# A change to a kernel

A Trainium2 kernel in raw Bass. Each change is traced through the code before it is run; then its result is given, and at the end why.

## The inputs

From the reference program:

~~~python
kernel_name = 'mk_conv_seq_d2_conv_nchw256_r2_c8f706'
~~~

The reference program's inputs, by name, type and shape:

~~~text
x: float32 [4, 128, 32, 32]
L0_conv_tm1_w: float32 [4, 128, 3, 3]
L0_conv_tm1_b: float32 [4]
L0_conv_tr1_w: float32 [2, 128, 3, 3]
L0_conv_tr1_b: float32 [2]
L0_conv_dcn1_w: float32 [128, 128, 3, 3]
L0_conv_bn1_g: float32 [128]
L0_conv_bn1_b: float32 [128]
L0_conv_tm2_w: float32 [4, 128, 3, 3]
L0_conv_tm2_b: float32 [4]
L0_conv_tr2_w: float32 [2, 128, 3, 3]
L0_conv_tr2_b: float32 [2]
L0_conv_dcn2_w: float32 [128, 128, 3, 3]
L0_conv_bn2_g: float32 [128]
L0_conv_bn2_b: float32 [128]
L1_conv_wq: float32 [16, 128]
L1_conv_bq: float32 [16]
L1_conv_wk: float32 [16, 128]
L1_conv_bk: float32 [16]
L1_conv_wv: float32 [128, 128]
L1_conv_bv: float32 [128]
L1_conv_gamma: float32 []
~~~

## The kernel

This version passes the check below. Parts that the changes do not touch are left out, as marked.

~~~python
import concourse.bass as bass
from concourse import mybir
from contextlib import ExitStack
def deform_resblock_attention(nc, x, tm_w, tm_b, tr_w, tr_b, dcn_w, bn_g, bn_b,
                              wq, bq, wk, bk, wv, bv, gamma, out, tables):
    f32, i32, bf16 = mybir.dt.float32, mybir.dt.int32, mybir.dt.bfloat16
    ALU, ACT, AX = mybir.AluOpType, mybir.ActivationFunctionType, mybir.AxisListType
    N, C, H, W = x.shape
    HW = H * W
    PIX = N * HW
    P = 128
    assert N * W == P and C == P
# ... lines 13 to 15 left out
    BANK = 512
    TS = HW // P
    TROWS = P // W
    GTILES = BANK // P
    IGROUPS = TS // GTILES
    GROUPS = N * IGROUPS
    GT = TAPS * GTILES
    ITILES = IGROUPS * GT
    TILES = GROUPS * GT
    DENSE_FROM = TAPS // 2
    DENSE = [2] * GROUPS
    MOST = max(DENSE)
    GATHER = [[k for k in range(TAPS) if not DENSE_FROM <= k < DENSE_FROM + d] for d in DENSE]
    STEPS = [len(taps) for taps in GATHER]
    FIRST = [sum(STEPS[:g]) for g in range(GROUPS + 1)]
    BLOCKS = [(g, s) for g in range(GROUPS) for s in range(STEPS[g])]
    NB = len(BLOCKS)
# ... lines 33 to 39 stand in the diff
    ST_RING = 6
    SEL_RING = 3
    PARTS = 3
    HK = PARTS * W
    ROUND = 12582912.0
    REACH = P - W
    BN_EPS = 1e-5
    D = wq.shape[0]
    LAYERS = 2
    BV = LAYERS * NOFF
    GAM = BV + C
    ROWLEN = GAM + 1
    Q_PARTS = "hhmmhl"
    K_PARTS = "hmhmlh"
    STACK = len(Q_PARTS) * D
    KROWS = STACK + 3
    PART_AT = {part: i * 2 * D for i, part in enumerate("hml")}
    COPIES = len(PART_AT)
    assert COPIES * 2 * D == STACK
    with ExitStack() as ctx:
        def sb(name, shape, dt=f32):
            return ctx.enter_context(nc.sbuf_tensor(name, shape, dt))
        def sem(name):
            return ctx.enter_context(nc.semaphore(name))
        X = sb("X", [P, PIX])
        A = [sb(f"A{l}", [P, PIX]) for l in range(LAYERS)]
# ... lines 66 to 93 left out
        HS = sb("HS", [HK, 2, MOST, 2, BANK], bf16)
        SEL = sb("SEL", [P, QT + 1, P], bf16)
        ST = sb("ST", [P, ST_RING, BANK])
        CTD = sb("CTD", [P, BANK])
        V = sb("V", [P, V_RING, GTILES, C])
        U = sb("U", [P, V_RING, GTILES, C])
        CT = sb("CT", [P, 2, BANK])
# ... lines 101 to 105 left out
        stats = sb("stats", [P, GROUPS, 6])
# ... lines 107 to 118 left out
        qk_T = sb("qk_T", [P, STACK])
        pick = sb("pick", [STACK, 2, STACK], bf16)
        wv_T = sb("wv_T", [P, C])
        cols_row = sb("cols_row", [1, 3, STACK])
        cols = sb("cols", [STACK, 3])
        nmax = sb("nmax", [P, N, TS])
        nmax_r = sb("nmax_r", [P, 2, TS])
        nmax_p = sb("nmax_p", [P, 2, 3, TS], bf16)
        einv = sb("einv", [P, N, TS])
        stacks = sb("stacks", [P, N, 2, HW], bf16)
        yT = ST[:, 0:2, :].rearrange("p r (t c) -> p (r t) c", c=C)
        dcn_nat = [A[1][:, l * C * TAPS:(l + 1) * C * TAPS] for l in range(LAYERS)]
        stack_words = stacks[:].rearrange("p n b k -> p (n b k)").bitcast(f32)
        off_nat = [A[1][0:NOFF, LAYERS * C * TAPS:(LAYERS + 1) * C * TAPS], stack_words[0:NOFF, 0:C * TAPS]]
        stack_tail = stack_words[:, C * TAPS:]
        HX = stack_tail[:, 0:2 * BANK].rearrange("p (r k) -> p r k", r=2)
        HATS = MOST * GTILES * 2 * W
        hatf, hatr = [stack_tail[:, 2 * BANK + j * HATS:2 * BANK + (j + 1) * HATS]
                      .rearrange("p (t a w) -> p t a w", a=2, w=W) for j in range(2)]
        F = A[1]
        probs = A[0][:].rearrange("p (r k) -> p r k", r=4)
        PRING = 4
        qk32 = XT[0:STACK, 0:TS, :].rearrange("p t k -> p (t k)")
        resid = XT[0:STACK, TS:2 * TS, :].rearrange("p t k -> p (t k)")
        pieces = XT[0:STACK, 2 * TS:2 * TS + TS // 2, :].rearrange("p t k -> p (t k)").bitcast(bf16)
        gflat = G[:].rearrange("p a b c -> p (a b c)")
        vT = gflat[:, 0:N * TS * (C + 1)].rearrange("p (n t c) -> p n t c", n=N, t=TS)
        parts = gflat[0:STACK, 5 * HW:5 * HW + HW // 2].bitcast(bf16)
        OUT = gflat[:, 6 * HW:7 * HW].rearrange("p (b k) -> p b k", b=2)
        seli = gflat[:, 0:(QT + 1) * P].bitcast(i32).rearrange("p (q j) -> p q j", j=P)
        bank = [ctx.enter_context(nc.psum_tensor(f"bank{i}", [P, BANK], f32))[:] for i in range(2)]
        pair = [ctx.enter_context(nc.psum_tensor(f"pair{i}", [P, 2 * BANK], f32)) for i in range(3)]
        bank += [pair[2][:, 0:BANK], pair[2][:, BANK:2 * BANK]]
        out_acc = bank[0:3]
# ... lines 153 to 156 left out
        conv_acc = pair[0][:, 0:BANK]
        dense_acc = pair[0][:, BANK:2 * BANK]
        hat_acc = pair[1][:, 0:BANK]
        job_acc = pair[1][:, BANK:2 * BANK]
# ... lines 161 to 203 left out
        misc_free = sem("misc_free")
        first_v = sem("first_v")
# ... lines 206 to 210 left out
        stack_first = sem("stack_first")
        pick_ready = sem("pick_ready")
        keymax_full = sem("keymax_full")
        keymax_free = sem("keymax_free")
        score_full = sem("score_full")
        max_split = sem("max_split")
        stack_full = sem("stack_full")
        expd = sem("expd")
        weighed = sem("weighed")
# ... lines 220 to 246 left out
        AHEAD = 2
        TURN_AT = {n: 2 + 2 * (n - AHEAD) for n in range(AHEAD, N)}
        SUMS_AT = {n: TURN_AT[N - 1] + 2 + 3 * (n - AHEAD) for n in range(AHEAD, N)}
        TURN_FIRST = {at: n for n, at in TURN_AT.items()}
        TURN_SECOND = {at + 1: n for n, at in TURN_AT.items()}
        PRODUCTS = {at: n for n, at in SUMS_AT.items()}
        SUM_X = {at + 1: n for n, at in SUMS_AT.items()}
        SUM_Y = {at + 2: n for n, at in SUMS_AT.items()}
        RELU = {at - 2: n for n, at in TURN_AT.items()}
        POSITIONS = max(SUM_Y) + 1
        WEIGHTS = {6: 1, POSITIONS + 1: 2, POSITIONS + 3: 3}
# ... lines 258 to 264 stand in the diff
            for at, count in enumerate(ROWS[g]):
                done = sum(ROWS[g][:at])
                USED[FIRST[g] - (g > 0) + at] = [(g, y) for y in range(done, done + count)]
        TAP_DONE = {i: (g, y // QT) for i, rows in USED.items() for g, y in rows if y % QT == QT - 1}
        def hat_op(i):
            g, s = BLOCKS[i]
            if g + 1 == GROUPS:
                return None
            return ({2: ("turn", 0), 3: ("spread", 0), 4: ("turn", 1), 6: ("spread", 1)} if g == 0 else
                    {0: ("turn", 0), 2: ("spread", 0), 4: ("turn", 1), 6: ("spread", 1)}).get(s)
        def hats_step(i):
            if i < 2:
                return 1, {0: "split", 1: "last"}[i]
            g, s = BLOCKS[i]
            if g + 2 >= GROUPS:
                return None, None
            return g + 2, {2: "first", 4: "split", 6: "last"}.get(s)
        def casts_step(i):
            if i < 2:
                return 1, {0: "top", 1: "middle"}[i]
            g, s = BLOCKS[i]
            if g + 2 >= GROUPS:
# ... lines 287 to 293 stand in the diff
            return (hat_acc if n < AHEAD else job_acc)[:, 0:TS * TAPS * NOFF]
        def setup_acc(i):
            return pair[0][:, BANK:2 * BANK] if i < 4 else job_acc
        def block_tile(i):
            g, s = BLOCKS[i]
# ... lines 299 to 316 stand in the diff
        def slot_max(n, step):
            return SLOT_MAX[n].get(step, ())
        def misc_jobs(n, step):
            return [job for job in MISC[n].get(step, ()) if job[1] < N]
        LAST_JOBS = [("y", N - 1, half) for half in range(2)]
# ... lines 322 to 360 stand in the diff
            def load_image(n):
                sp.dma_start(X[:, n * HW:(n + 1) * HW], x[n].rearrange("c h w -> c (h w)")).then_inc(x_in[n], 16)
            def load_dcn(m):
                sp.dma_start(dcn_nat[m][:], dcn_w[m].rearrange("o c i j -> o (c i j)")).then_inc(dcnw_in[m], 16)
            def write_table(l, n):
                sp.wait_ge(xt_dve, l * N + n + 1)
                sp.wait_ge(xt_act, l * N + n + 1)
                for s, (dy, dx) in enumerate(CORNERS):
                    first = TABLE_AT[n] + W + 1 - (dy * W + dx)
                    sp.dma_start(tables[min(n, 1)][first:first + HW, s * C:(s + 1) * C].rearrange("(t p) c -> p t c", p=P),
                                 XT[:, n * TS:(n + 1) * TS, :]).then_inc(table_out[l][n], 16)
# ... lines 372 to 404 left out
            for n in range(N):
                for half in range(2):
                    sp.wait_ge(out_ready, n * 2 + half + 1)
                    sp.dma_start(out[n].rearrange("c h w -> c (h w)")[:, half * BANK:(half + 1) * BANK],
# ... lines 409 to 412 left out
        def _(pool):
# ... lines 414 to 432 left out
            for j, held in enumerate((Q_PARTS, K_PARTS)):
                for b, part in enumerate(held):
                    at = PART_AT[part] + j * D
                    last = pool.tensor_copy(pick[:, j, b * D:(b + 1) * D], identb[0:STACK, at:at + D])
            last.then_inc(pick_ready, 1)
            for l in range(LAYERS):
                pool.wait_ge(fill_out, 16 * FILLS)
                for i, (g, s) in enumerate(BLOCKS):
# ... lines 441 to 446 left out
                    for r in range(GTILES):
# ... lines 448 to 450 left out
                        at = block_tile(i) + r
                        pool.indirect_dma_start(
                            G[:, i % UNITS, r, :], None, tables[min(n, 1)][:, :],
                            bass.IndirectOffsetOnAxis(rowi[:, at:at + 1], 0)) \
                            .then_inc(gathered[i % UNITS][r], 16)
            pool.wait_ge(turned_cp[1], NB)
            pool.memset(stacks[STACK:KROWS, :, 0, :], 1.0).then_inc(ones_ready, 1)
            pool.wait_ge(ones_ready, 1)
            pool.memset(vT[:, :, :, C:C + 1], 1.0).then_inc(ones_ready, 1)
            pool.wait_ge(ones_ready, 2)
        @block.scalar
        def _(act):
# ... lines 463 to 468 left out
            for l in range(LAYERS):
                def relu_input(n):
                    if l:
                        own = slice(n * HW, (n + 1) * HW)
                        act.activation(XN[1][:, own], A[0][:, own], ACT.Relu, bias=bn_shift,
                                       scale=bn_scale).then_inc(xn_ready, 1)
                def z_copy(n):
                    act.wait_ge(z_pe, l * N + n + 1)
                    act.copy(ZS[:].rearrange("p x t j -> p t x j"),
                             z_acc(n).rearrange("p (t x j) -> p t x j", t=TS, x=KH)).then_inc(z_act, 1)
                def u_copy(n):
                    act.wait_ge(u_pe, l * N + n + 1)
                    act.copy(US[:].rearrange("p t y j -> p (t y j)"), u_acc).then_inc(u_act, 1)
                def xt_copy(n):
# ... lines 483 to 485 left out
                    act.copy(XT[:, n * TS + 4:(n + 1) * TS, :], turn_acc(n, 1)[:]).then_inc(xt_act, 1)
                def setup(i):
                    act.wait_ge(setup_pe, i + 1)
                    if i == 0:
                        act.copy(off_T[0][:], setup_acc(i)[:, 0:TAPS * NOFF])
                        act.copy(rowb[:, 0:NOFF], setup_acc(i)[:, 128:128 + NOFF])
                    elif i < 7:
                        m, third = divmod(i - 1, 3)
                        k0, k1 = (0, 4, 8, 9)[third:third + 2]
                        act.copy(dcn_T[m][:, k0:k1, :].rearrange("p k o -> p (k o)"), setup_acc(i)[:, 0:(k1 - k0) * P])
                    else:
                        act.copy(off_T[1][:], setup_acc(i)[:, 0:TAPS * NOFF])
                        act.copy(rowb[:, NOFF:ROWLEN], setup_acc(i)[:, 128:128 + ROWLEN - NOFF])
                        act.copy(wv_T[:], setup_acc(i)[:, 384:512])
                        act.copy(cols[:], setup_acc(i)[0:STACK, 60:63])
                        for j in range(2):
                            at = 320 + j * 32
                            act.copy(qk_T[:].rearrange("p (c j d) -> p c j d", j=2, d=D)[:, :, j, :],
                                     setup_acc(i)[:, at:at + D].unsqueeze(1).broadcast_to([P, COPIES, D]))
                    act.drain().then_inc(setup_cp, 1)
                if l:
                    act.wait_ge(norm_ready, 1)
                    act.wait_ge(acc_cp[0], GROUPS)
# ... lines 509 to 535 left out
                def hats_top(g):
# ... lines 537 to 540 left out
                    act.copy(HP[:, g % 2, 0:tiles, :, 0, :].rearrange("p t a w -> p (t a) w"),
                             hatf[:, 0:tiles].rearrange("p t a w -> p (t a) w")).then_inc(hats_high[l], 1)
                def hats_middle(g):
                    act.wait_ge(hats_rest[l], g + 1)
                    tiles = DENSE[g] * GTILES
                    act.copy(HP[:, g % 2, 0:tiles, :, 1, :].rearrange("p t a w -> p (t a) w"),
                             hatr[:, 0:tiles].rearrange("p t a w -> p (t a) w")).then_inc(hats_mid[l], 1)
                def hats_copy(g, j):
                    act.wait_ge(hats_turned[l], TAP0[g] + j + 1)
                    act.copy(HS[:, g % 2, j, :, :].rearrange("q a p -> q (a p)"),
                             hat_acc.bitcast(bf16)[0:HK, :]).then_inc(hs_ready[l], 1)
                def column_copy(g, j):
# ... lines 553 to 556 left out
                    act.copy(HX[:, d % 2, :], hat_acc).then_inc(hx_ready[l], 1)
                def dense_copy(g, j):
# ... lines 559 to 562 left out
                    act.copy(CTD[:], dense_acc).then_inc(dense_cp[l], 1)
                def group_copy(g):
                    act.wait_ge(conv_mm[l], FIRST[g + 1])
                    act.copy(A[l][:, g * BANK:(g + 1) * BANK], conv_acc).then_inc(acc_cp[l], 1)
# ... lines 567 to 576 left out
                for i, (g, s) in enumerate(BLOCKS):
# ... lines 578 to 580 left out
                    act.copy(CT[:, i % 2, :], turn_bank).then_inc(turned_cp[l], 1)
                    if i + 3 < NB:
                        if BLOCKS[i + 3][1] == 0 and BLOCKS[i + 3][0] % IGROUPS == 0:
                            act.wait_ge(wgt_ready, l * N + BLOCKS[i + 3][0] // IGROUPS + 1)
                        scale(i + 3, range(0, GTILES // 2))
                    if i and hat_op(i - 1):
                        what, j = hat_op(i - 1)
                        (hats_copy if what == "turn" else column_copy)(BLOCKS[i - 1][0] + 1, j)
# ... lines 589 to 594 left out
                    made, what = casts_step(i)
                    if what == "top":
                        hats_top(made)
                    if what == "middle":
# ... lines 599 to 609 left out
                group_copy(GROUPS - 1)
                act.wait_ge(var_ready, l + 1)
                act.sqrt(root, veps).then_inc(root_ready, 1)
            act.activation(warm[:], ones[:, 0:1], ACT.Exp)
            act.wait_ge(norm_ready, 2)
            def relu(n):
                for half in range(2):
                    own = slice(n * HW + half * BANK, n * HW + (half + 1) * BANK)
                    act.wait_ge(res_add, 2 * n + half + 1)
                    act.activation(F[:, own], F[:, own], ACT.Relu, bias=bn_shift).then_inc(f_ready, 1)
            def cols_of(half):
                return slice(half * BANK, (half + 1) * BANK) if half is not None else slice(0, HW)
            def misc_copy(job):
                what, n, half = job
                if what == "p":
# ... lines 625 to 627 left out
                    act.activation(qk32[:, cols_of(half)], job_bank(job)[0:STACK], ACT.Identity,
                                   bias=cols[:, 0:1]).then_inc(qk_cp, 1)
                    if n:
                        act.wait_ge(qk_cp, 2 * n + half + 1)
                        act.sem_inc(misc_free, 1)
                if what in "qk" and (n or what == "q"):
                    act.wait_ge(misc_full, JOB[job] + 1)
                    act.copy(stacks[0:STACK, n, "qk".index(what), cols_of(half)],
                             job_bank(job)[0:STACK]).then_inc(stack_ready, 1)
                    if n:
                        act.wait_ge(stack_ready, 2 + 4 * (n - 1) + 2 * "qk".index(what) + half + 1)
                        act.sem_inc(misc_free, 1)
            def high(n, half=None):
                act.wait_ge(qk_cp, 2 * n + (half if half is not None else 1) + 1)
                if n:
                    act.wait_ge(pieces_ready, piece_no(n - 1, 1) + 1)
                act.copy(parts[:, cols_of(half)], qk32[:, cols_of(half)]).then_inc(part_cast, 1)
# ... lines 645 to 654 stand in the diff
                    act.wait_ge(misc_full, JOB["y", n - 1, 1] + 1)
                for t in range(YD, TS):
# ... lines 657 to 672 stand in the diff
                high(0, half)
            for half in range(2):
                middle(0, half)
            for half in range(2):
                misc_copy(("q", 0, half))
            relu(1)
# ... lines 679 to 699 stand in the diff
                    for job in misc_jobs(n, step):
                        misc_copy(job)
                    if n + 1 < N and step == SPLIT + 1:
                        rows_copy(n + 1)
                    high_at, middle_at = (4, 5) if n == 0 else (1, 3)
                    if n + 2 < N and step == high_at:
                        high(n + 2)
                    if n + 2 < N and step == middle_at:
                        middle(n + 2)
                    if n + 1 < N and step == TS - 1:
                        exps(n + 1, 0)
# ... lines 711 to 714 left out
        def _(dve):
            steps = [0]
            def step(instruction):
                steps[0] += 1
                instruction.then_inc(dve_step, 1)
                dve.wait_ge(dve_step, steps[0])
# ... lines 721 to 734 left out
            def tile_range(n0, n1):
                return slice(n0 * ITILES, n1 * ITILES)
            def positions(n0, n1):
                tiles = tile_range(n0, n1)
                off = OFT[:, n0:n1, :, :].rearrange("p n t j -> p j (n t)")
                cur = slice(n0 * TS, n1 * TS)
# ... lines 741 to 743 left out
                dve.tensor_tensor(rowpos[:, :, 0, cur], base[:, :, cur], off[:, 0:4:2], ALU.subtract)
                dve.tensor_copy(rowpos[:, :, 1, cur], base[:, :, cur])
                step(dve.tensor_tensor(rowpos[:, :, 2, cur], base[:, :, cur], off[:, 0:4:2], ALU.add))
                for a in range(2):
# ... lines 748 to 751 left out
                    dve.tensor_tensor(dst[:, 0], src, cross, ALU.subtract)
# ... lines 753 to 755 left out
            def sample_rows(n0, n1):
# ... lines 757 to 762 left out
                for n in range(n0, n1):
                    own = tile_range(n, n + 1)
                    last = dve.tensor_scalar(rowi[:, own], rowf[:, own], float(TABLE_AT[n] + W + 1), None, ALU.add)
                last.then_inc(rows_ready, 1)
            def bilinear_weights(n):
                tiles = tile_range(n, n + 1)
                step(dve.tensor_tensor(dist[:, 0], pos[:, :, tiles], low[:, :, tiles], ALU.subtract))
# ... lines 770 to 779 left out
            for l in range(LAYERS):
# ... lines 781 to 803 left out
                positions(1, AHEAD)
                sample_rows(1, AHEAD)
                dve.wait_ge(wgt_ready, l * N + 1)
                def corner_sums(i):
                    for r in range(GTILES):
                        tile = block_tile(i) + r
                        dve.wait_ge(gathered[i % UNITS][r], gathers(l, i))
                        dve.wait_ge(scaled[l], GTILES * i + r + 1)
                        for corner_no, to in ((1, V), (2, U)):
                            last = dve.scalar_tensor_tensor(
                                to[:, i % V_RING, r, :], G[:, i % UNITS, r, corner_no * C:(corner_no + 1) * C],
# ... lines 815 to 821 stand in the diff
                def hats_first(g):
                    tiles = DENSE[g] * GTILES
                    at = g * GT + DENSE_FROM * GTILES
                    hat2 = hatf[:, 0:tiles].rearrange("p t a w -> p (t a) w")
                    step(dve.tensor_tensor(
                        hatf[:, 0:tiles],
                        pos[:, :, at:at + tiles].rearrange("p a t -> p t a").unsqueeze(3)
                        .broadcast_to([P, tiles, 2, W]),
                        grid_w[:].unsqueeze(1).unsqueeze(1).broadcast_to([P, tiles, 2, W]), ALU.subtract))
                    step(dve.scalar_tensor_tensor(hat2, hat2, -1.0, hat2, ALU.mult, ALU.max))
                    dve.tensor_scalar(hat2, hat2, 1.0, -1.0, ALU.min, ALU.add).then_inc(hats_full[l], 1)
                def hats_split(g):
# ... lines 834 to 836 left out
                    dve.tensor_tensor(hatr[:, 0:tiles].rearrange("p t a w -> p (t a) w"),
                                      hatf[:, 0:tiles].rearrange("p t a w -> p (t a) w"),
                                      HP[:, g % 2, 0:tiles, :, 0, :].rearrange("p t a w -> p (t a) w"),
                                      ALU.subtract).then_inc(hats_rest[l], 1)
                def hats_last(g):
# ... lines 842 to 844 left out
                    dve.tensor_tensor(HP[:, g % 2, 0:tiles, :, 2, :].rearrange("p t a w -> p (t a) w"),
                                      hatr[:, 0:tiles].rearrange("p t a w -> p (t a) w"),
                                      HP[:, g % 2, 0:tiles, :, 1, :].rearrange("p t a w -> p (t a) w"),
                                      ALU.subtract).then_inc(hats_ready[l], 1)
# ... lines 849 to 857 left out
                def group_stats(g):
                    dve.wait_ge(acc_cp[l], g + 1)
                    dve.bn_stats(stats[:, g, :], A[l][:, g * BANK:(g + 1) * BANK]).then_inc(acc_stats[l], 1)
# ... lines 861 to 869 left out
                for i, (g, s) in enumerate(BLOCKS):
# ... lines 871 to 873 left out
                    if more:
                        if BLOCKS[i + 2][1] == 0 and BLOCKS[i + 2][0] % IGROUPS == 0:
                            dve.wait_ge(wgt_ready, l * N + BLOCKS[i + 2][0] // IGROUPS + 1)
# ... lines 877 to 881 left out
                    made, what = hats_step(i)
                    if what == "first":
                        hats_first(made)
                    if what == "split":
                        hats_split(made)
                    if what == "last":
# ... lines 888 to 898 left out
                group_stats(GROUPS - 1)
                dve.wait_ge(acc_stats[l], GROUPS)
# ... lines 901 to 912 left out
                dve.tensor_tensor(bn_shift, bn[l][:, 1:2], mscale, ALU.subtract).then_inc(norm_ready, 1)
            dve.wait_ge(norm_ready, LAYERS)
            dve.wait_ge(acc_cp[1], GROUPS)
            def add_residual(n):
                for half in range(2):
                    own = slice(n * HW + half * BANK, n * HW + (half + 1) * BANK)
                    dve.scalar_tensor_tensor(F[:, own], F[:, own], bn_scale, X[:, own], ALU.mult,
                                             ALU.add).then_inc(res_add, 1)
            def cols_of(half):
                return slice(half * BANK, (half + 1) * BANK) if half is not None else slice(0, HW)
            def take_high(n, half=None):
                at = cols_of(half)
                dve.wait_ge(part_cast, cast_no(n, half or 0) + 1)
                dve.scalar_tensor_tensor(resid[:, at], parts[:, at], cols[:, 1:2], qk32[:, at],
                                         ALU.mult, ALU.add).then_inc(resid_ready, 1)
            def take_middle(n, half=None):
                at = cols_of(half)
                dve.wait_ge(part_cast, cast_no(n, 2 + half if half is not None else 1) + 1)
                if n:
                    dve.wait_ge(misc_full, JOB["k", n - 1, 1] + 1)
                dve.scalar_tensor_tensor(pieces[:, at], parts[:, at], cols[:, 2:3], resid[:, at],
                                         ALU.mult, ALU.add).then_inc(pieces_ready, 1)
            def first_stack(half):
                dve.wait_ge(misc_full, JOB["k", 0, half] + 1)
                dve.tensor_copy(stacks[0:STACK, 0, 1, cols_of(half)],
                                job_bank(("k", 0, half))[0:STACK]).then_inc(stack_first, 1)
            def key_max(n, t):
# ... lines 940 to 956 stand in the diff
                    tiles = min(3, TS - t)
                    sums = out_acc[t // 3][:, 0:tiles * (C + 1)].rearrange("p (t c) -> p t c", c=C + 1)[:, :, C]
                    dve.reciprocal(einv[:, n, t:t + tiles], sums).then_inc(einv_ready, 1)
                dve.wait_ge(einv_ready, 3 * (n + 1))
                for t in range(YD):
                    dve.tensor_scalar(yT[:, t, :], out_tile(t)[:, 0:C], einv[:, n, t:t + 1], None,
                                      ALU.mult).then_inc(y_ready, 1)
            def misc_copy(job):
                what, n, half = job
                if what == "v":
                    dve.wait_ge(misc_full, JOB[job] + 1)
                    dve.tensor_tensor(vT[:, n, 4 * half:4 * half + 4, 0:C],
                                      job_bank(job).rearrange("p (t c) -> p t c", c=C),
                                      rowb[:, BV:BV + C].unsqueeze(1).broadcast_to([P, 4, C]),
                                      ALU.add).then_inc(misc_free if n else first_v, 1)
                if what == "y":
# ... lines 973 to 975 left out
                    dve.scalar_tensor_tensor(OUT[:, half, :], job_bank(job), rowb[:, GAM:GAM + 1],
                                             F[:, n * HW + half * BANK:n * HW + (half + 1) * BANK],
                                             ALU.mult, ALU.add).then_inc(out_ready, 1)
                    dve.wait_ge(out_ready, 2 * n + half + 1)
                    dve.sem_inc(misc_free, 1)
            add_residual(0)
            add_residual(1)
            for half in range(2):
                take_high(0, half)
            for half in range(2):
# ... lines 986 to 1010 stand in the diff
                        split_max(n + 1)
                    for job in misc_jobs(n, at):
                        misc_copy(job)
                    high_at, middle_at = (4, 5) if n == 0 else (2, 4)
                    if n + 2 < N and at == high_at:
                        take_high(n + 2)
                    if n + 2 < N and at == middle_at:
                        take_middle(n + 2)
                    if n + 3 < N and at == 4:
                        add_residual(n + 3)
            normalise(N - 1)
            for job in LAST_JOBS:
                misc_copy(job)
        @block.tensor
        def _(pe):
# ... lines 1026 to 1035 left out
            for l in range(LAYERS):
                def turn_input(n, half):
                    if n >= AHEAD:
                        if half:
                            pe.wait_ge(xt_dve, l * N + n + 1)
                        elif n > AHEAD:
                            pe.wait_ge(xt_act, l * N + n)
                    elif l * N + n:
# ... lines 1044 to 1052 left out
                def products(n, half):
                    if half == 0:
# ... lines 1055 to 1059 left out
                        elif n > AHEAD:
                            pe.wait_ge(off_ready, l * N + n)
                        elif l and n == 0:
# ... lines 1063 to 1085 left out
                def setup(i):
# ... lines 1087 to 1101 left out
                    elif i < SETUPS - 1:
                        m, third = divmod(i - 1, 3)
# ... lines 1104 to 1106 left out
                    else:
                        pe.wait_ge(small_in, 16 * SMALL)
                        pe.wait_ge(consts_dve, 2 + MASKS)
                        for j in range(3):
                            pe.matmul(setup_acc(i)[0:STACK, 60 + j:61 + j], cols_row[:, j, :], ones[:, 0:1],
# ... lines 1112 to 1133 left out
                    turn_input(0, 1)
                    products(0, 0)
                    products(0, 1)
                    sum_x(0)
                    sum_y(0)
                for n in range(1, AHEAD):
                    image_in(n)
                    turn_input(n, 0)
                    turn_input(n, 1)
                    products(n, 0)
                    products(n, 1)
# ... lines 1145 to 1151 stand in the diff
                        pe.wait_ge(corner[l], GTILES * (i + 1))
                    if i:
                        pe.wait_ge(turned_cp[l], i)
                    for r in range(GTILES):
                        to = turn_bank[:, r * P:(r + 1) * P]
                        last = pe.matmul(to, V[:, i % V_RING, r, :], ident, start=True, stop=by_dve, is_transpose=True)
                        if not by_dve:
                            last = pe.matmul(to, U[:, i % V_RING, r, :], ident, start=False, stop=True,
                                             is_transpose=True)
                    last.then_inc(turned[l], 1)
                def turn_hats(g, j):
# ... lines 1163 to 1179 left out
                def spread_rows(g, y):
                    j, t = divmod(y, QT)
# ... lines 1182 to 1187 left out
                def use_dense(g, y):
                    j, t = divmod(y, QT)
# ... lines 1190 to 1203 left out
                def conv(i):
                    g, s = BLOCKS[i]
# ... lines 1206 to 1208 left out
                    pe.matmul(conv_acc, dcn_T[l][:, GATHER[g][s], :], CT[:, i % 2, :], start=(s == 0),
                              stop=(s == STEPS[g] - 1)).then_inc(conv_mm[l], 1)
# ... lines 1211 to 1226 left out
                for i, (g, s) in enumerate(BLOCKS):
# ... lines 1228 to 1249 left out
                    if hat_op(i):
                        what, j = hat_op(i)
                        (turn_hats if what == "turn" else spread_columns)(g + 1, j)
# ... lines 1253 to 1257 left out
            pe.wait_ge(acc_cp[1], GROUPS)
            pe.wait_ge(identb_ready, 1)
            def misc_job(job):
                what, n, half = job
                to = job_bank(job)
                if misc_uses(job) > 0:
                    pe.wait_ge(misc_free, misc_uses(job))
                if what == "p":
                    if n == 1:
                        if half == 0:
                            pe.wait_ge(stack_ready, 2)
                        else:
                            pe.wait_ge(stack_first, 2)
                    pe.wait_ge(f_ready, 2 * n + half + 1)
                    last = pe.matmul(to[0:STACK], qk_T[:], F[:, n * HW + half * BANK:n * HW + (half + 1) * BANK],
                                     start=True, stop=True)
                elif what in "qk":
                    pe.wait_ge(pieces_ready, piece_no(n, half) + 1)
                    last = pe.matmul(to[0:STACK], pick[:, "qk".index(what), :],
                                     pieces[:, half * BANK:(half + 1) * BANK], start=True, stop=True)
                elif what == "v":
                    for j in range(4):
                        at = n * HW + (4 * half + j) * P
                        last = pe.matmul(to[:, j * P:(j + 1) * P], F[:, at:at + P], wv_T[:], start=True, stop=True)
                else:
                    pe.wait_ge(y_ready, n * YD + min(4 * half + 4, YD))
                    if half:
                        pe.wait_ge(y_act, (n + 1) * (TS - YD))
                    last = transposes(to, [yT[:, 4 * half + j, :] for j in range(4)])
                last.then_inc(misc_full, 1)
            def key_scores(n, t):
                if t == 0:
# ... lines 1290 to 1353 stand in the diff
            warm_up(3, misc[:])
            pe.wait_ge(pick_ready, 1)
            for job in FIRST_JOBS[4:]:
                misc_job(job)
            key_scores(0, 0)
            key_scores(0, 1)
# ... lines 1360 to 1397 stand in the diff
                        key_scores(n + 1, t)
                    for job in jobs:
                        misc_job(job)
            for job in LAST_JOBS:
                misc_job(job)
_LAYER = ['tm{}_w', 'tm{}_b', 'tr{}_w', 'tr{}_b', 'dcn{}_w', 'bn{}_g', 'bn{}_b']
_ATTN = ['wq', 'bq', 'wk', 'bk', 'wv', 'bv', 'gamma']
def kernel(**inputs):
    import numpy as _np
    import concourse.bacc as _bacc
    from concourse import mybir as _mybir
# ... lines 1409 to 1427 left out
~~~

## The check

Each version is built for the chip and then run in the instruction-level simulator with its race detector on. The run must end, and the outputs must be finite and agree with the reference within bounds. A version can fail by a data race, a semaphore race, a deadlock, NaN or inf, wrong values, a read of memory that it has not written, or a refusal by the build. The simulator fills memory that was never written with NaN and refuses most reads of bytes that still belong to an earlier tile.

## Change 1, to the kernel above

~~~diff
--- before.py
+++ after.py
@@ -33,7 +33,7 @@
     TAP0 = [sum(DENSE[:g]) for g in range(GROUPS + 1)]
     NT = TAP0[GROUPS]
     QT = TS
-    ADD_STEPS = (1, 3, 5)
+    ADD_STEPS = [(1, 3, 5)] * (GROUPS - 1) + [tuple(range(STEPS[GROUPS - 1]))]
     CORNERS = [(0, 0), (0, 1), (1, 0), (1, 1)]
     UNITS = 4
     V_RING = 4
@@ -258,7 +258,7 @@
         LATE_SETUP = {POSITIONS + 1 + i: 4 + i for i in range(4)}
         SETUPS = 8
         assert POSITIONS < FIRST[3] and max(WEIGHTS) + 3 < FIRST[4]
-        ROWS = [[2, 3, 3, 3, 3, 2] if g == 0 else [2, 2, 2, 2, 3, 3, 2] for g in range(GROUPS)]
+        ROWS = [[2, 3, 3, 3, 3, 2]] + [[2, 2, 2, 2, 3, 3, 2]] * (GROUPS - 2) + [[3, 3, 2, 3, 3, 2]]
         USED = {}
         for g in range(GROUPS):
             assert sum(ROWS[g]) == QT * DENSE[g]
@@ -287,7 +287,7 @@
                 return None, None
             return g + 2, {3: "top", 5: "middle"}.get(s)
         def added(i):
-            return sum(s in ADD_STEPS for g, s in BLOCKS[:i])
+            return sum(s in ADD_STEPS[g] for g, s in BLOCKS[:i])
         def turn_acc(n, half):
             return xt_acc[half] if n < AHEAD else job_acc
         def z_acc(n):
@@ -299,18 +299,17 @@
             return g * GT + GATHER[g][s] * GTILES
         def gathers(l, i):
             return 16 * (l * len(range(i % UNITS, NB, UNITS)) + i // UNITS + 1)
-        HALVES = 2 * TS
         FIRST_JOBS = [("p", 0, 0), ("p", 0, 1), ("v", 0, 0), ("v", 0, 1),
                       ("q", 0, 0), ("k", 0, 0), ("q", 0, 1), ("k", 0, 1)]
         START_JOBS = [("p", 1, 0), ("p", 1, 1)]
-        MISC = {0: {0: (("q", 1, 0), ("q", 1, 1)), 1: (("k", 1, 0), ("k", 1, 1)), 2: (("p", 2, 0),),
+        MISC = {0: {0: (("q", 1, 0), ("q", 1, 1), ("k", 1, 0)), 1: (("k", 1, 1),), 2: (("p", 2, 0),),
                     3: (("p", 2, 1),), 4: (("v", 1, 0),), 5: (("v", 1, 1),),
                     6: (("q", 2, 0), ("q", 2, 1)), 7: (("k", 2, 0), ("k", 2, 1))}}
         for n in range(1, N):
             MISC[n] = {0: (("p", n + 2, 0), ("p", n + 2, 1)), 1: (("v", n + 1, 0),), 2: (("v", n + 1, 1),),
                        3: (("y", n - 1, 0),), 4: (("y", n - 1, 1),), 5: (("q", n + 2, 0), ("q", n + 2, 1)),
                        6: (("k", n + 2, 0), ("k", n + 2, 1))}
-        SLOT_MAX = [{2: (0, 1), 3: (2, 3), 4: (4, 5), 5: (6, 7)},
+        SLOT_MAX = [{1: (0,), 2: (1, 2), 3: (3,), 4: (4, 5), 5: (6, 7)},
                     {0: (0,), 1: (1, 2), 2: (3,), 3: (4, 5), 4: (6,), 5: (7,)},
                     {0: (0, 1), 1: (2, 3), 2: (4,), 3: (5,), 4: (6,), 5: (7,)}, {}]
         SPLIT = 5
@@ -322,39 +321,35 @@
         JOBS = FIRST_JOBS + START_JOBS + [j for n in range(N) for step in range(TS) for j in misc_jobs(n, step)] \
             + LAST_JOBS
         JOB = {job: i for i, job in enumerate(JOBS)}
-        TWO_BANKS = 6
         OWN_BANK = {("q", 0, 0): pair[0][:, 0:BANK], ("k", 0, 0): pair[0][:, BANK:2 * BANK],
                     ("q", 0, 1): out_acc[2][:]}
         for half in range(2):
             OWN_BANK["p", 0, half] = pair[1][:, half * BANK:(half + 1) * BANK]
             OWN_BANK["v", 0, half] = out_acc[half][:]
-        for what in "pqk":
-            OWN_BANK[what, 1, 0] = out_acc[2][:]
+        OWN_BANK["p", 1, 0] = out_acc[2][:]
+        for half in range(2):
+            OWN_BANK["q", 1, half] = pair[0][:, half * BANK:(half + 1) * BANK]
         OWN_BANK["y", N - 1, 1] = pair[1][:, 0:BANK]
         def job_bank(job):
             return OWN_BANK[job] if job in OWN_BANK else misc[:]
         def misc_uses(job):
             uses = JOB[job] - len(FIRST_JOBS)
-            return uses - 1 if uses < TWO_BANKS or job == LAST_JOBS[1] else uses
-        def pass_no(n, j):
-            return j if n == 0 else HALVES + (n - 1) * TS + j
+            if job[:2] == ("q", 1):
+                return 0
+            if job == ("k", 1, 0):
+                return len(START_JOBS)
+            return uses - 1 if job in START_JOBS or job == LAST_JOBS[1] else uses
         def cast_no(n, i):
             return i if n == 0 else 4 + 2 * (n - 1) + i
         def piece_no(n, i=0):
             return i if n == 0 else n + 1
         def max_no(n, t):
-            return (t if t < 4 else t + 1) if n == 0 else TS + 2 + (n - 1) * (TS + 1) + t
-        def rows_no(n, half):
-            return 5 * half + 4 if n == 0 else max_no(n, TS)
-        def prob_slot(n, j):
-            if n == 0:
-                return probs[:, j % HALVES // 2 % PRING, j % 2 * BANK:(j % 2 + 1) * BANK]
-            return probs[:, ((n - 1) * TS + j) % PRING, :]
+            return n * (TS + 1) + t
         YD = 2 * 3
         def out_tile(t):
             return out_acc[t // 3][:, (t % 3) * (C + 1):(t % 3 + 1) * (C + 1)]
         def keymax_pair(n, t):
-            return pair[t % 2 if n == 0 and t < 4 else 0]
+            return pair[t % 2 if n == 0 else 0]
         block = ctx.enter_context(nc.Block())
         @block.sync
         def _(sp):
@@ -645,10 +640,9 @@
             def middle(n, half=None):
                 act.wait_ge(resid_ready, piece_no(n, half) + 1)
                 act.copy(parts[:, cols_of(half)], resid[:, cols_of(half)]).then_inc(part_cast, 1)
-            def rows_copy(n, half=None):
-                act.wait_ge(keymax_full, rows_no(n, half) + 1)
-                act.copy(stacks[STACK:KROWS, n, 1, cols_of(half)], pair[0][STACK:KROWS, cols_of(half)]) \
-                    .then_inc(stack_full, 1)
+            def rows_copy(n):
+                act.wait_ge(keymax_full, max_no(n, TS) + 1)
+                act.copy(stacks[STACK:KROWS, n, 1, :], pair[0][STACK:KROWS, :]).then_inc(stack_full, 1)
             def normalise(n):
                 act.wait_ge(einv_ready, 3 * (n + 1))
                 if n:
@@ -657,16 +651,11 @@
                     act.activation(yT[:, t, :], out_tile(t)[:, 0:C], ACT.Copy,
                                    scale=einv[:, n, t:t + 1]).then_inc(y_act, 1)
             def exps(n, j):
-                i = pass_no(n, j)
+                i = n * TS + j
                 act.wait_ge(score_full, i + 1)
-                if n == 0:
-                    if j >= TS:
-                        act.wait_ge(weighed, j - TS + 1)
-                    act.activation(prob_slot(0, j), pair[1][:, j % 2 * BANK:(j % 2 + 1) * BANK],
-                                   ACT.Exp).then_inc(expd, 1)
-                else:
-                    act.wait_ge(weighed, i - PRING + 1 if n > 1 or j >= PRING else TS + 2 * j + 2)
-                    act.activation(prob_slot(n, j), pair[1][:], ACT.Exp).then_inc(expd, 1)
+                if i >= PRING:
+                    act.wait_ge(weighed, i - PRING + 1)
+                act.activation(probs[:, i % PRING, :], pair[1][:], ACT.Exp).then_inc(expd, 1)
             relu(0)
             for half in range(2):
                 misc_copy(("p", 0, half))
@@ -679,21 +668,14 @@
             for job in START_JOBS:
                 misc_copy(job)
             high(1)
-            rows_copy(0, 0)
+            rows_copy(0)
             exps(0, 0)
+            middle(1)
             for n in range(N):
                 for step in range(TS):
                     if n and step == 0:
                         normalise(n - 1)
-                    if n == 0:
-                        exps(0, 2 * step + 1)
-                        if step == 0:
-                            middle(1)
-                        if step + 1 < TS:
-                            exps(0, 2 * step + 2)
-                        if step == 1:
-                            rows_copy(0, 1)
-                    elif step + 1 < TS:
+                    if step + 1 < TS:
                         exps(n, step + 1)
                     if n == 0 and step == 0:
                         relu(2)
@@ -815,7 +797,7 @@
                                 wgt[:, tile:tile + 1, corner_no], to[:, i % V_RING, r, :], ALU.mult, ALU.add)
                         last.then_inc(corner[l], 1)
                 def add_halves(i):
-                    if BLOCKS[i][1] in ADD_STEPS:
+                    if BLOCKS[i][1] in ADD_STEPS[BLOCKS[i][0]]:
                         dve.wait_ge(corner[l], GTILES * (i + 1))
                         dve.tensor_tensor(V[:, i % V_RING], V[:, i % V_RING], U[:, i % V_RING], ALU.add) \
                             .then_inc(halves_added[l], 1)
@@ -940,17 +922,16 @@
                 dve.wait_ge(keymax_full, max_no(n, t) + 1)
                 dve.tensor_reduce(nmax[:, n, t:t + 1], keymax_pair(n, t)[:], axis=AX.X, op=ALU.max,
                                   negate=True).then_inc(keymax_free, 1)
-            def split_max(n, half=None):
-                own = slice(half * 4, half * 4 + 4) if half is not None else slice(0, TS)
-                dve.wait_ge(keymax_free, n * TS + own.stop)
+            def split_max(n):
+                dve.wait_ge(keymax_free, n * TS + TS)
                 b = n % 2
-                step(dve.tensor_copy(nmax_p[:, b, 0, own], nmax[:, n, own]))
-                step(dve.tensor_tensor(nmax_r[:, b, own], nmax[:, n, own], nmax_p[:, b, 0, own], ALU.subtract))
-                step(dve.tensor_copy(nmax_p[:, b, 1, own], nmax_r[:, b, own]))
-                dve.tensor_tensor(nmax_p[:, b, 2, own], nmax_r[:, b, own], nmax_p[:, b, 1, own],
+                step(dve.tensor_copy(nmax_p[:, b, 0, :], nmax[:, n, :]))
+                step(dve.tensor_tensor(nmax_r[:, b, :], nmax[:, n, :], nmax_p[:, b, 0, :], ALU.subtract))
+                step(dve.tensor_copy(nmax_p[:, b, 1, :], nmax_r[:, b, :]))
+                dve.tensor_tensor(nmax_p[:, b, 2, :], nmax_r[:, b, :], nmax_p[:, b, 1, :],
                                   ALU.subtract).then_inc(max_split, 1)
             def normalise(n):
-                dve.wait_ge(weighed, pass_no(n + 1, 0))
+                dve.wait_ge(weighed, (n + 1) * TS)
                 if n:
                     dve.wait_ge(misc_full, JOB["y", n - 1, 1] + 1)
                 for t in range(0, TS, 3):
@@ -986,25 +967,19 @@
                 take_middle(0, half)
             for half in range(2):
                 first_stack(half)
-            for t in range(4):
+            for t in range(TS):
                 key_max(0, t)
-            split_max(0, 0)
+            split_max(0)
             for half in range(2):
                 misc_copy(("v", 0, half))
             take_high(1)
-            key_max(0, 4)
             for n in range(N):
                 for at in range(TS):
                     if n and at == 0:
                         normalise(n - 1)
                     if n == 0 and at == 0:
                         take_middle(1)
-                        key_max(0, 5)
-                        key_max(0, 6)
                         add_residual(2)
-                    if n == 0 and at == 1:
-                        key_max(0, 7)
-                        split_max(0, 1)
                     for t in slot_max(n, at):
                         key_max(n + 1, t)
                     if n + 1 < N and at == SPLIT:
@@ -1145,7 +1120,7 @@
                     sum_x(n)
                     sum_y(n)
                 def turn(i):
-                    by_dve = BLOCKS[i][1] in ADD_STEPS
+                    by_dve = BLOCKS[i][1] in ADD_STEPS[BLOCKS[i][0]]
                     if by_dve:
                         pe.wait_ge(halves_added[l], added(i + 1))
                     else:
@@ -1290,64 +1265,51 @@
                     pe.wait_ge(stack_ready, 2 + 4 * n)
                     pe.wait_ge(stack_first, 1)
                     if n:
-                        pe.wait_ge(stack_full, n + 1)
-                elif n or t > 4:
+                        pe.wait_ge(stack_full, n)
+                elif n:
                     pe.wait_ge(keymax_free, n * TS + t)
-                elif t == 4:
-                    pe.wait_ge(stack_first, 2)
-                    pe.wait_ge(stack_full, 1)
                 elif t > 1:
                     pe.wait_ge(keymax_free, t - 1)
+                    if t == 4:
+                        pe.wait_ge(stack_first, 2)
                 for half in range(2):
                     last = pe.matmul(keymax_pair(n, t)[:, half * BANK:(half + 1) * BANK],
                                      stacks[0:STACK, n, 1, t * P:(t + 1) * P],
                                      stacks[0:STACK, n, 0, half * BANK:(half + 1) * BANK], start=True, stop=True)
                 last.then_inc(keymax_full, 1)
-            def max_rows(n, half=None):
-                pe.wait_ge(max_split, half + 1 if n == 0 else n + 2)
-                for t in range(4 * half, 4 * half + 4) if n == 0 else range(TS):
+            def max_rows(n):
+                pe.wait_ge(max_split, n + 1)
+                for t in range(TS):
                     last = pe.matmul(pair[0][STACK:KROWS, t * P:(t + 1) * P], nmax_p[:, n % 2, :, t], identb[:],
                                      start=True, stop=True)
                 last.then_inc(keymax_full, 1)
             def scores(n, j):
-                i = pass_no(n, j)
-                if j == 0 or n == 0 and j == TS:
-                    pe.wait_ge(stack_full, n + 2 if n or j else 1)
+                i = n * TS + j
+                if j == 0:
+                    pe.wait_ge(stack_full, n + 1)
                     pe.wait_ge(ones_ready, 2)
-                if n:
+                if i:
                     pe.wait_ge(expd, i)
-                    for half in range(2):
-                        last = pe.matmul(pair[1][:, half * BANK:(half + 1) * BANK],
-                                         stacks[0:KROWS, n, 0, j * P:(j + 1) * P],
-                                         stacks[0:KROWS, n, 1, half * BANK:(half + 1) * BANK], start=True, stop=True)
-                else:
-                    if j > 1:
-                        pe.wait_ge(expd, j - 1)
-                    half, tile = divmod(j, TS)
-                    last = pe.matmul(pair[1][:, j % 2 * BANK:(j % 2 + 1) * BANK],
-                                     stacks[0:KROWS, 0, 0, tile * P:(tile + 1) * P],
-                                     stacks[0:KROWS, 0, 1, half * BANK:(half + 1) * BANK], start=True, stop=True)
+                for half in range(2):
+                    last = pe.matmul(pair[1][:, half * BANK:(half + 1) * BANK],
+                                     stacks[0:KROWS, n, 0, j * P:(j + 1) * P],
+                                     stacks[0:KROWS, n, 1, half * BANK:(half + 1) * BANK], start=True, stop=True)
                 last.then_inc(score_full, 1)
             def weigh(n, j, half):
-                pe.wait_ge(expd, pass_no(n, j) + 1)
-                tile = j % TS
-                if n == 0:
-                    half = j // TS
-                    if j == 0:
-                        pe.wait_ge(first_v, 2)
-                    if j == TS:
-                        pe.wait_ge(misc_free, TWO_BANKS)
+                pe.wait_ge(expd, n * TS + j + 1)
+                if n == 0 and j == 0:
+                    pe.wait_ge(first_v, 2)
+                    pe.wait_ge(misc_free, len(START_JOBS))
                 for t in range(half * 4, half * 4 + 4):
                     if n and j == 0:
                         if t < YD:
                             pe.wait_ge(y_ready, (n - 1) * YD + (t // 3 + 1) * 3)
                         else:
                             pe.wait_ge(y_act, n * (TS - YD))
-                    at = t % 4 if n == 0 else t
                     last = pe.matmul(out_acc[t // 3][:, (t % 3) * (C + 1):(t % 3 + 1) * (C + 1)],
-                                     prob_slot(n, j)[:, at * P:(at + 1) * P], vT[:, n, tile, :],
-                                     start=(tile == 0 and t % 3 == 0), stop=(tile == TS - 1), skip_group_check=True)
-                if half or n == 0:
+                                     probs[:, (n * TS + j) % PRING, t * P:(t + 1) * P], vT[:, n, j, :],
+                                     start=(j == 0 and t % 3 == 0), stop=(j == TS - 1), skip_group_check=True)
+                if half:
                     last.then_inc(weighed, 1)
             for job in FIRST_JOBS[:4]:
                 misc_job(job)
@@ -1360,38 +1322,24 @@
             for i, job in enumerate(START_JOBS):
                 key_scores(0, 2 + i)
                 misc_job(job)
-            max_rows(0, 0)
+            for t in range(4, TS):
+                key_scores(0, t)
+            max_rows(0)
             scores(0, 0)
-            key_scores(0, 4)
             for n in range(N):
                 for step in range(TS):
                     maxes = list(slot_max(n, step))
                     jobs = list(misc_jobs(n, step))
-                    if n == 0:
-                        scores(0, 2 * step + 1)
-                        weigh(0, 2 * step, 0)
-                    else:
-                        if step + 1 < TS:
-                            scores(n, step + 1)
-                        if step == 0 and jobs:
-                            misc_job(jobs.pop(0))
-                        weigh(n, step, 0)
+                    if step + 1 < TS:
+                        scores(n, step + 1)
+                    if jobs[1:] and (n or step) or jobs == [("k", 1, 1)]:
+                        misc_job(jobs.pop(0))
+                    weigh(n, step, 0)
                     if n + 1 < N and step == TS - 1:
                         scores(n + 1, 0)
-                    if n == 0 and step < 2:
-                        key_scores(0, (5, 7)[step])
                     if maxes:
                         key_scores(n + 1, maxes.pop(0))
-                    if n == 0:
-                        if step + 1 < TS:
-                            scores(0, 2 * step + 2)
-                        weigh(0, 2 * step + 1, 0)
-                        if step == 0:
-                            key_scores(0, 6)
-                        if step == 1:
-                            max_rows(0, 1)
-                    else:
-                        weigh(n, step, 1)
+                    weigh(n, step, 1)
                     if n + 1 < N and step == SPLIT + 1:
                         max_rows(n + 1)
                     for t in maxes:
~~~

### Trace

1. Hunks in order.
- `ADD_STEPS` becomes one tuple per group; the last group adds at every step.
- `ROWS` gets a six-entry list for the last group.
- `added` indexes per group.
- `HALVES` goes; `MISC[0]` and `SLOT_MAX[0]` move jobs.
- `OWN_BANK` and `misc_uses` change: q(1,0) and q(1,1) go to the two banks of `pair[0]`, and k(1,*) goes to `misc[:]`. `pass_no`, `rows_no` and `prob_slot` go; `max_no` becomes linear.
- ACT: one `rows_copy(0)`, and full-width `exps` for n = 0.
- DVE: all eight `key_max(0,t)` and one `split_max(0)` before the loop.
- PE: `turn` indexes per group; `key_scores`, `max_rows`, `scores`, `weigh` and the loop are unified over n.

2. Sizes. With W = 32, N = 4 and HW = 1024 (fitting `N * W == P` and two 512 halves per image): TS = 8, GTILES = 4, GROUPS = 8, seven gather steps per group, NB = 56, QT = 8. STACK is 6·D; D = 16 gives 96, and KROWS = 99.

3. Does the last `ROWS` list keep its assertion? 3+3+2+3+3+2 = 16 = QT·2. Rows sit at blocks 48 to 53. Tap 0 ends at block 50 and tap 1 at block 53 (formerly 51 and 54). Tap 1's column spread comes from `hat_op(48)` (g = 6, s = 6), and row 8 is used at block 51. The copy at `hat_op(i - 1)` happens at ACT's block 49, two blocks earlier. The bodies of `spread_rows` and `use_dense` are left out; nothing printed is violated.

4. Do halves and turns count alike? `added(i+1)` for i = 49 is 7·3+1 = 22, and for i = 55 it is 28. `add_halves` uses the same test and increments once per block, waiting on `corner[l]` first. In `turn`, `if not by_dve` skips the U transpose exactly where DVE added U. The call sites of `add_halves` lie in lines left out, so whether block 55 (s = 6, newly an adding step) gets its call is not visible. If it did not, PE would wait for 28 for ever; no printed line shows that.

5. Prologue on PE: `key_scores(0,0)`, `(0,1)`, then `(0,2)`, p10, `(0,3)`, p11, `(0,4..7)`. Banks alternate by `pair[t % 2 if n == 0 else 0]`. For t = 2 the wait is `keymax_free` ≥ 1, so `key_max(0,0)` has left `pair[0]`; for t = 7 it is ≥ 6, so `key_max(0,5)` has left `pair[1]`. At t = 4, key columns 512 and up are needed, and `pe.wait_ge(stack_first, 2)` covers them. DVE runs `key_max(0,t)` on `keymax_full` ≥ t+1, with no dependence on anything later in its own queue.

6. `max_rows(0)` writes rows 96:99 of both `pair[0]` banks. Might a reduction still read there? It waits for `max_split` ≥ 1, and `split_max(0)` waits `keymax_free` ≥ 8, so all eight reads are over. Its `keymax_full` increment is the ninth; `rows_copy(0)` waits `max_no(0,8)+1` = 9. For n = 1 the values are 10 to 17 for key scores and 18 for the rows. These agree.

7. `scores(0,0)` overwrites `pair[1]`. It waits `stack_full` ≥ 1, which follows every `key_max(0,*)`. Later scores wait `expd` ≥ i, so the single pair is read before reuse. `exps` i writes slot i%4; from i = 4 it waits `weighed` ≥ i−3, the weigh that read that slot. `weighed` is incremented only at half 1, after both halves. At i = 8, `scores(1,0)` waits `stack_full` ≥ 2.

8. Does q10 destroy live data in `pair[0]`, since `misc_uses` returns 0? PE issued `scores(0,0)` before it, and that waited `stack_full` ≥ 1, set by `rows_copy(0)`, the last reader. q10 further waits `pieces_ready` ≥ 3, set by `take_middle(1)`. That needs `part_cast` = 6 from `middle(1)`, issued by ACT after `exps(0,0)`. No loop arises: `middle(1)` needs `resid_ready` 3 from `take_high(1)`, which DVE issues before its loop.

9. `misc_free` by hand. p10 and p11 raise it to 2, q10 and q11 to 4, k10 to 5, k11 to 6. k10 goes to `misc`, last used by p11; it waits 2. Could q copies satisfy that wait early? All of these increments are on ACT, in order, each behind a wait on its copy, so reaching 2 means p11 was read. k11 has uses = 5, hence k10 was read. p20 waits 6, v10 waits 8, q20 waits 10. Each later job but the last waits for its predecessor, so DVE and ACT increments do not overtake one another. `weigh(0,0,*)` waits `first_v` 2 and `misc_free` 2, releasing banks 0 and 1 from v and `out_acc[2]` from p10.

10. Job order against `JOB`. At step 0 the condition `(n or step)` is false, so q10, q11, k10 follow the weighs. At step 1 `jobs == [("k", 1, 1)]` issues k11 before the key scores. At step 6 q20 goes first and q21 later. Order is always kept, so `misc_full` thresholds hold.

11. `key_scores(1,0)` at step 1 needs `stack_ready` ≥ 6. ACT gives 2 from n = 0, then q10, q11, k10 in step 0 and k11 in step 1. ACT before k11 needs only `exps(0,2)`, fed by `scores(0,2)`, issued by PE earlier in step 1. The same wait proves the q results left `pair[0]`. `stack_full` ≥ 1 covers the rows.

12. Middle and late trips. At step 2, `key_scores(1,2)` waits `keymax_free` 10, which `key_max(1,1)` supplies at DVE step 2. At step 5, tiles 6 and 7 precede `split_max(1)`. At step 6 PE issues `max_rows(1)` before q21; ACT copies q20, q21, then runs `rows_copy(1)`. At step 7 k20, `scores(1,0)`, k21 need only exps from step 6 and copies already queued; ACT reaches `exps(1,0)` after k21's copy. q20's `pieces_ready` 4 comes from `middle(2)` and `take_middle(2)` at step 5, with `high(2)` at 4 after p21 at 3. No cycle.

13. PSUM flags in `weigh`: t = 0, 3 and 6 start their banks at j = 0; t = 1, 2, 4, 5 and 7 find cleared bits and overwrite, as the Trainium skill on PSUM describes for disjoint columns sharing a bank. The half split puts t = 4 after t = 3, with no other writer of that bank between. Each tile then sums j = 0 to 7 over all q positions of the image.

14. Weighing. The riskiest printed access is q(1,*) in `pair[0]` with no `misc_free` wait, closed by the `stack_full` wait in `scores(0,0)` before it and by `stack_ready` ≥ 6 in `key_scores(1,0)` after it. The remaining doubt is the unseen call site of `add_halves` for the last block, which would give a hang. The printed lines point to a pass.

Verdict before the run: it passes the check (chance of passing: 82 in 100).

### Result

The version passed the check. It also gave the right result on a Trainium2 chip.

## Why change 1 passed

A near version deadlocked:

~~~text
DeadlockException: Deadlock detected!
simulate(): machine quiescent with 18 timeline(s) still parked — deadlock:
  core 0 I-11716: parked on SemWait { wait: SyncWait { sync_type: semaphore, id: 182, ant_name: Some("stack_ready"), wait_mode: sem_ge_imm, wait_value: Some(6), wait_reg: None }, receive_overhead_ns: 12 }
  core 0 I-12376: parked on SemWait { wait: SyncWait { sync_type: semaphore, id: 96, ant_name: Some("barrier_Pool_Activation_PE_DVE_SP_gather"), wait_mode: sem_ge_imm, wait_value: Some(4), wait_reg: None }, receive_overhead_ns: 8 }
[cut]
~~~

From that version to this one:

~~~diff
--- before.py
+++ after.py
@@ -1266,5 +1266,5 @@
                     pe.wait_ge(stack_first, 1)
                     if n:
-                        pe.wait_ge(stack_full, n + 1)
+                        pe.wait_ge(stack_full, n)
                 elif n:
                     pe.wait_ge(keymax_free, n * TS + t)
@@ -1333,5 +1333,5 @@
                     if step + 1 < TS:
                         scores(n, step + 1)
-                    if jobs[1:] and (n or step):
+                    if jobs[1:] and (n or step) or jobs == [("k", 1, 1)]:
                         misc_job(jobs.pop(0))
                     weigh(n, step, 0)
~~~

The tightest place is image 1's first key scores, which `SLOT_MAX[0]` now starts at step 1. `key_scores(1,0)` waits `stack_ready` ≥ 2 + 4·1 = 6: two increments from q(0,*), then q(1,0), q(1,1), k(1,0) and k(1,1). PE issues in order, so k(1,1) must come earlier on PE. `jobs == [("k", 1, 1)]` puts it before `weigh(n, step, 0)`, ahead of the key scores.

In the near version `jobs[1:]` is empty at step 1, so k(1,1) stays in the loop after them. The count stops at 5. The message shows I-11716 parked on `stack_ready` 6; it does not print the engine. In the printed code two waits ask for 6: PE's in `key_scores(1,0)`, and ACT's in `misc_copy` of k(1,1). ACT's stands behind its own copy of k(1,1), which makes the sixth increment, so the parked wait is PE's.

The other differing line was a second block that this run did not reach. `stack_full` ≥ n + 1 = 2 needs `rows_copy(1)`, which needs `max_rows(1)`, issued by PE only after these key scores. Before the change two half copies for image 0 made 2 right; now a single `rows_copy(0)` gives 1, so `n` is right. That this line alone would hang is not run.

The rule, from the code: a wait on an in-order engine may not need work queued behind it on that engine. The version also gave the right result on a chip.

The trace in hindsight. Steps 10 and 11 decided it: k(1,1) goes "before the key scores", `stack_ready` counts 2 + 4 = 6, and `stack_full` ≥ 1 is met by the single `rows_copy(0)`. These are the two lines in which the near version differs. Recounting the other values (`keymax_full` 9 and 18, `misc_free` 2, 5, 6, 8 and 10, `added` 22 and 28, blocks 48 to 53) gives the same numbers. Step 4 left the call of `add_halves` for block 55 open and step 3 the bodies of `spread_rows` and `use_dense`, all in left-out lines; the pass settles that neither hangs or spoils values here. D = 16 in step 2 is `wq.shape[0]`, as the input list gives it.

To carry over. When a change moves work earlier on an in-order engine or merges two increments into one, recount each affected semaphore wait and check that every increment it needs can arise without anything queued behind that wait on the same engine.
